# A change to a kernel

A Trainium2 kernel in raw Bass. Each change is traced through the code before it is run; then its result is given, and at the end why.

## The inputs

From the reference program:

~~~python
kernel_name = 'mk_decoder_preln_d1_seqx_r4_d7d0c3'
~~~

The reference program's inputs, by name, type and shape:

~~~text
x: float32 [16, 256, 256]
ctx_1024: float32 [16, 256, 256]
L0_attn_Wq: float32 [256, 256]
L0_attn_Wk: float32 [256, 256]
L0_attn_Wv: float32 [256, 256]
L0_attn_Wo: float32 [256, 256]
L0_attn_omega: float32 [128, 64]
L0_attn_W1: float32 [256, 1024]
L0_attn_b1: float32 [1024]
L0_attn_W2: float32 [1024, 256]
L0_attn_b2: float32 [256]
L0_attn_gamma: float32 [256]
L0_attn_beta: float32 [256]
L0_xattn_edge_index: int32 [2, 16]
L0_xattn_Wq: float32 [256, 256]
L0_xattn_bq: float32 [256]
L0_xattn_Wk: float32 [256, 256]
L0_xattn_bk: float32 [256]
L0_xattn_Wv: float32 [256, 256]
L0_xattn_bv: float32 [256]
L0_ffn_Wg: float32 [16, 256]
L0_ffn_W1: float32 [16, 256, 176]
L0_ffn_W2: float32 [16, 176, 256]
L0_ffn_W3: float32 [16, 256, 176]
~~~

## The kernel

This version passes the check below. Parts that the changes do not touch are left out, as marked.

~~~python
from contextlib import ExitStack
import concourse.bass as bass
from concourse import mybir
F32 = mybir.dt.float32
F32R = mybir.dt.float32r
I32 = mybir.dt.int32
BF16 = mybir.dt.bfloat16
ALU = mybir.AluOpType
ACT = mybir.ActivationFunctionType
AX_X = mybir.AxisListType.X
P = 128
LN_EPS = 1e-5
ATTN_LN_EPS = 1e6
FEAT_EPS = 1e-6
def decoder(nc, x, ctxT, WqT, WkT, Wv, Wo, omegaT, W1, b1, W2, b2, gamma, beta,
            xWqT, xbq, xWkT, xbk, xWvT, xbv, WgT, E1, E3, E2, out):
    NSEQ, S, D = x.shape
    DC = D // P
    TS = S // P
# ... lines 20 to 22 left out
    FF = W1.shape[1]
# ... lines 24 to 35 left out
    ATW = S + P
# ... lines 37 to 60 left out
    with ExitStack() as stack:
# ... lines 62 to 77 left out
        before = sb("before", [P, P])
# ... lines 79 to 131 left out
        wv, wo = (cut(pair(n, DC * D), "p (c n) -> p c n", c=DC) for n in ("wv", "wo"))
        phi = sb1("phi", [P, 4, H, M])
        qpT = sb1("qpT", [P, H, S])
        kpT = sb1("kpT", [P, H, S])
        xnT, attnT = (cut(pair(n, DC * S), "p (c s) -> p c s", c=DC) for n in ("xnT", "attnT"))
        attn_cols = 2 * (2 * DC * H * M + 2 * DC * D) + 4 * H * M + 2 * H * S + 4 * DC * S
        up_cols = NE * 2 * INTER
        assert 2 * up_cols <= attn_cols
        w1 = cut(pair("w1", DC * FF), "p (c n) -> p c n", c=DC)
        hT = cut(pair("hT", DC * S), "p (c s) -> p c s", c=DC)
        w2 = cut(pair("w2", FC * D), "p (c n) -> p c n", c=FC)
        hidden_cols = 2 * (DC * FF + DC * S)
# ... lines 144 to 149 left out
        fT = cut(pair("fT", FC * S), "p (f s) -> p f s", f=FC)
        part_raw = sb1("part_raw", [P, UP + 2 * D])
        part_rest_hi = sb1("part_rest_hi", [P, D], F32R)
        xwv = cut(pair("xwv", DC * D), "p (c n) -> p c n", c=DC)
        y = sb1("y", [P, TS, D])[:, :, :]
        attn = y
        freed_cols += 2 * FC * S + UP + 3 * D + 2 * DC * D + TS * D
# ... lines 157 to 159 left out
        xn2T, qT, v2, prT, ctx = (cut(pair(n, DC * S), "p (c s) -> p c s", c=DC) for n in (
            "xn2T", "qT", "v2", "prT", "ctx"))
        freed_cols += 2 * DC * S
        xwq = cut(pair("xwq", DC * D), "p (c n) -> p c n", c=DC)
# ... lines 164 to 171 left out
        relu_v1 = sb1("relu_v1", [P, 4 * S + TS * H * V1W])
        relu = relu_v1[:, 0:4 * S].rearrange("p (a b s) -> p a b s", a=2, b=2)
        v1 = relu_v1[:, 4 * S:].rearrange("p (t h d) -> p t h d", t=TS, h=H)
        assert TS * TOPK * RW <= 4 * S + TS * H * V1W
# ... lines 176 to 209 left out
        ps = stack.enter_context(nc.psum_tensor("ps", [P, 8, 512], F32))
# ... lines 211 to 222 left out
        xnT_hi, attnT_hi, hT_hi, xn2T_hi, qT_hi, v2_hi, prT_hi, ctx_hi = (sem(f"{n}_hi_ready") for n in (
            "xnT", "attnT", "hT", "xn2T", "qT", "v2", "prT", "ctx"))
        cross_w_ps, cross_w_ready, shifted = (sem(n) for n in ("cross_w_ps", "cross_w_ready", "shifted"))
        ctx_ready = sem("ctx_ready")
# ... lines 227 to 232 left out
        xnT_ps, xnT_ready = sem("xnT_ps"), sem("xnT_ready")
        proj_ps, nmax_ready, phi_ready = sem("proj_ps"), sem("nmax_ready"), sem("phi_ready")
        v_ps, v1_ready = sem("v_ps"), sem("v1_ready")
# ... lines 236 to 239 left out
        attnT_ps, attnT_ready = sem("attnT_ps"), sem("attnT_ready")
        wo_ps, y_ready = sem("wo_ps"), sem("y_ready")
        zT_ps, hT_ready = sem("zT_ps"), sem("hT_ready")
        w1_ps, relu_ready, fT_ready = sem("w1_ps"), sem("relu_ready"), sem("fT_ready")
        w2_ps, xb2_ready, x1_ready = sem("w2_ps"), sem("xb2_ready"), sem("x1_ready")
        xn2T_ps, xn2T_ready = sem("xn2T_ps"), sem("xn2T_ready")
        q_ps, qT_ready = sem("q_ps"), sem("qT_ready")
        score_ps, snmax_ready, pr_ready, rsum_ready = (sem(n) for n in (
            "score_ps", "snmax_ready", "pr_ready", "rsum_ready"))
        v2_ps, v2_ready, prT_ps, prT_ready = sem("v2_ps"), sem("v2_ready"), sem("prT_ps"), sem("prT_ready")
        av_ps, xbv_ready, x2_ready = sem("av_ps"), sem("xbv_ready"), sem("x2_ready")
# ... lines 251 to 277 left out
        def hold(eng, s, value):
            eng.wait_ge(s, value)
# ... lines 280 to 324 left out
        def _(sp):
# ... lines 326 to 384 left out
            def turn(i, a, f, b, r, nxt):
# ... lines 386 to 391 left out
                if b is not None:
                    if not (isinstance(b, int) and b == NSEQ - 1):
                        sp.wait_ge(ctx_ready, b + 1)
# ... lines 395 to 451 left out
        def _(pool):
# ... lines 453 to 464 left out
            for lo in (0, S):
# ... lines 466 to 492 left out
            def split_ctx(seq):
                hold(pool, ctx_loaded, (seq + 1) * 16)
                pool.tensor_copy(ctx[0], ctx_raw).then_inc(ctx_hi, 1)
                hold(pool, ctx_hi, seq + 1)
                pool.tensor_tensor(ctx[1], ctx_raw, ctx[0].bitcast(F32), ALU.subtract).then_inc(ctx_ready, 1)
# ... lines 498 to 545 left out
            def turn(i, a, f, b, r, nxt):
# ... lines 547 to 552 left out
                if first(i):
# ... lines 554 to 559 left out
                    pool.tensor_tensor(xwv[1], raw_xv[:, :, :], xwv[0].bitcast(F32), ALU.subtract)\
# ... lines 561 to 572 left out
                if b is not None and not last_cross:
                    add_bias(b, bv_sb, xn2_ready, xbv_ready)
                    if last_ffn:
                        load_experts_up()
                    if not (isinstance(b, int) and b == NSEQ - 1):
                        hold(pool, v2_ps, b + 1)
                        pool.wait_ge(score_ps, b + 1)
                        split_ctx(b + 1)
                if r is not None and not last_turn:
                    keep_rows(r)
                if last_cross:
                    keep_rows(r + 1)
                if r is not None and not last_ffn and not buffer_of(r):
                    place_rows(r)
                if last_cross:
                    load_experts_last()
                if nxt is not None:
                    root(0, nxt, eps_ln)
                if b is not None and not last_ffn:
                    root(3, b, eps_ln)
                if r is not None and not last_ffn:
                    store_rows(r)
                if f is not None:
                    root(2, f, eps_ln)
                if last_ffn:
                    root(3, b, eps_ln)
                if a is not None:
                    root(1, a, eps_attn)
                if last_ffn:
                    load_experts_down()
                    place_rows(r)
                    store_rows(r)
            def load(dst, src, s):
                pool.dma_start(dst, src).then_inc(s, 16)
            def load_experts_up():
                pool.wait_ge(parts_kept, NE * 6 * 16 + 16)
                pool.wait_ge(wo_ps, NSEQ)
                load(e13_lo[0], up_lo_dram[:, 0], em_loaded)
                load(e13_lo[1], up_lo_dram[:, 1], em_loaded)
                load(e13_hi[:, 0], up_hi_dram[:, 0], em_loaded)
                pool.wait_ge(w1_ps, NSEQ * 4)
                load(e13_hi[:, 1], up_hi_dram[:, 1], em_loaded)
            def load_experts_down():
                pool.wait_ge(w2_ps, NSEQ)
                load(e2a[0], down_hi_dram, e2_loaded)
                load(e2b[0:LO + IR], rest_dram, e2_loaded)
            def load_experts_last():
                pool.wait_ge(score_ps, NSEQ)
                load(e2a[1], down_lo_dram, e2_loaded)
            root(0, 0, eps_ln)
            pool.wait_ge(ffn_loaded, 16 * 6)
            pool.wait_ge(cross_loaded, 16 * 7)
            in_turns(pool, turn)
            pool.wait_ge(x2_ready, NSEQ)
            pool.memset(hid, 0.0).then_inc(hid_zero, 1)
            pool.wait_ge(row_ready, 2)
            pool.wait_ge(placed, NSEQ * 16 * TOPK * TS)
            for o in range(2):
                pool.indirect_dma_start(edge[:, o, :], None, row_dram, bass.IndirectOffsetOnAxis(edge_i[:, o:o + 1], 0))\
                    .then_inc(edges_loaded, 16)
            def scatter(s, u):
                hold(pool, sidx_ready, s + 1)
                hold(pool, yg_ready, s + 1)
                hold(pool, may_add, s + 1)
                pool.indirect_dma_start(out_rows, bass.IndirectOffsetOnAxis(sidx[:, u:u + 1], 0), yg[:, u, :], None,
                                        bounds_check=NT * P - 1, oob_is_err=False, compute_op=ALU.add).then_inc(scattered[u], 16)
            in_groups(lambda s, u, last: scatter(s, u), pool)
        @block.tensor
        def _(pe):
            def mm(out_, lhsT, rhs, start=True, stop=True):
                return pe.matmul(out_, lhsT, rhs, start=start, stop=stop)
            def keep_clock(bank, n):
                for _ in range(n):
                    mm(ps[:, bank, 0:S], ident[:, :], mask[:, 0:S])
            def turn_tiles(bank, src):
                for c in range(DC):
                    for t in range(TS):
                        lo = c * S + t * P
                        last = pe.transpose(ps[:, bank, lo:lo + P], src[:, t, c * P:(c + 1) * P], ident[:, :])
                return last
            def mm3(out_, lhsT, rhs, at_l, at_r, start, stop):
                mm(out_, lhsT[0][at_l], rhs[0][at_r], start, False)
                mm(out_, lhsT[0][at_l], rhs[1][at_r], False, False)
# ... lines 656 to 666 stand in the diff
                    for c in range(DC):
                        last = mm3(ps[:, bank, e * S:(e + 1) * S], w, srcT, cols(c, e * P, P), cols(c, 0, S),
                                   c == 0, c == DC - 1)
                return last
            def fuse(n):
                for c in range(DC):
                    for h in range(H):
                        lo = n * H * D + h * D + c * P
                        last = mm(ps[:, 2 * n + c, h * M:(h + 1) * M], raw_wT[:, lo:lo + P], raw_wT[:, 2 * H * D:])
                    last.then_inc(fused_ps, 1)
            def beta_w1(lo, hi):
                for ff in range(lo, hi):
                    for c in range(DC):
                        last = mm(ps[:, 4, ff:ff + 1], raw_w1[:, c, ff * P:(ff + 1) * P], bet_sb[:, c:c + 1],
                                  c == 0, c == DC - 1)
                return last
            def turn_cross_weights():
                pe.wait_ge(cross_loaded, 16 * 7)
                for bank, raw in ((6, raw_xq), (7, raw_xk)):
                    for e in range(DC):
                        for c in range(DC):
                            lo = e * D + c * P
                            last = pe.transpose(ps[:, bank, lo:lo + P], raw[:, c, e * P:(e + 1) * P], ident[:, :])
                    last.then_inc(cross_w_ps, 1)
            def score_weights():
                pe.wait_ge(cross_w_ready, 3)
                for c in range(DC):
                    for e in range(DC):
                        mm(ps[:, 6, c * D:(c + 1) * D], nat_q[:, e, c * P:(c + 1) * P], nat_k[:, e, :],
                           e == 0, e == DC - 1)
                for c in range(DC):
                    for e in range(DC):
                        mm(ps[:, 7, D + c:D + c + 1], nat_k[:, e, c * P:(c + 1) * P], bq_sb[:, e:e + 1],
                           e == 0, e == DC - 1)
                for t in range(TS):
                    for e in range(DC):
                        mm(ps[:, 7, D + DC + t:D + DC + t + 1], bk_rows[:, e, :], bq_sb[:, e:e + 1],
                           e == 0, e == DC - 1)
                for e in range(DC):
                    last = mm(ps[:, 7, 0:D], bk_rows[:, e, :], nat_q[:, e, :], e == 0, e == DC - 1)
                last.then_inc(cross_w_ps, 1)
            def turn_next(a):
                pe.wait_ge(xn_ready, a + 1)
                turn_tiles(5, xn_next).then_inc(xnT_ps, 1)
            def turn_router_rows(b, bank):
                pe.wait_ge(xn3_ready, b + 1)
                turn_tiles(bank, xn3).then_inc(xn3T_ps, 1)
            def router(b, bank):
                pe.wait_ge(xn3T_ready, b + 1)
                for t in range(TS):
                    for c in range(DC):
                        last = mm(ps[:, bank, t * NE:(t + 1) * NE], xn3T[:, c, t * P:(t + 1) * P], wg_sb[:, c, :],
                                  c == 0, c == DC - 1)
                last.then_inc(logit_ps, 1)
            def turn(i, a, f, b, r, nxt):
                last_ffn = isinstance(i, int) and i == NSEQ
                last_cross = isinstance(i, int) and i == NSEQ + 1
                def project(g, w):
                    t = g % TS
                    for c in range(DC):
                        last = mm3(ps[:, g, :], xnT, w, cols(c, t * P, P), cols(c, 0, H * M), c == 0, c == DC - 1)
# ... lines 728 to 736 stand in the diff
                        pe.wait_ge(split_lo, 4)
                    pe.wait_ge(xnT_ready, a + 1)
                    by_token(5, xnT, wv).then_inc(v_ps, 1)
                    project(0, wq)
                if b is not None:
                    pe.wait_ge(ctx_ready, b + 1)
                    if not last_ffn:
                        by_token(7, ctx, xwv).then_inc(v2_ps, 1)
                    if last_cross:
                        pe.wait_ge(x2_ready, b)
                        keep_clock(2, 3)
                    elif not first(b):
                        pe.wait_ge(logit_ready, b)
                    if last_ffn:
                        keep_clock(0, 8)
                    pe.wait_ge(xn2_ready, b + 1)
                    turn_tiles(6, xn2).then_inc(xn2T_ps, 1)
                if a is not None:
                    project(1, wq)
                if last_ffn:
                    keep_clock(0, 2)
                if f is not None:
                    pe.wait_ge(z_ready, f + 1)
                    turn_tiles(4, y).then_inc(zT_ps, 1)
                if last_cross:
                    turn_router_rows(b - 1, 0)
                if b is not None:
                    pe.wait_ge(xn2T_ready, b + 1)
                    by_feature(6, xn2T, xwq).then_inc(q_ps, 1)
                if last_cross:
                    router(b - 1, 1)
                if f is not None:
# ... lines 769 to 775 stand in the diff
                    if not last_ffn:
# ... lines 777 to 788 stand in the diff
                    pe.wait_ge(oh_ready, r + 1)
                    oh_rows = oh[:, :, :].rearrange("p t e -> p (t e)")
                    mm(ps[:, 5, 0:TS * NE], before_01[:, :], oh_rows)
                    mm(ps[:, 5, TS * NE:2 * TS * NE], ones_01[:, :], oh_rows).then_inc(rank_ps, 1)
                if f is not None:
                    if a is not None:
                        pe.wait_ge(phi_ready, a * 4 + 2)
                    ffn_in(2, 0)
                if f is not None:
                    ffn_in(3, 1)
                if a is not None:
                    if f is not None:
                        pe.wait_ge(relu_ready, f * 4 + 2)
                    if first(a):
                        pe.wait_ge(split_lo, N_ATTN_SPLIT)
                    project(2, wk)
                    project(3, wk)
                if isinstance(i, int) and i == NSEQ + 2:
                    keep_clock(2, 6)
                if r is not None and not last_ffn and not last_cross:
                    count_choices()
                if last_ffn:
                    by_token(6, ctx, xwv).then_inc(v2_ps, 1)
                def ffn_out(t, lo, hi):
                    for ff in range(lo, hi):
                        last = mm3(ps[:, 4, t * D:(t + 1) * D], fT, w2, cols(ff, t * P, P), cols(ff, 0, D),
                                   ff == 0, ff == FC - 1)
                    return last
                if f is not None:
                    pe.wait_ge(fT_ready, f * 4 + 2)
                    ffn_out(0, 0, FC // 2)
                if last_cross:
                    keep_clock(2, 5)
                if b is not None:
                    pe.wait_ge(pr_ready, b + 1)
                    turn_tiles(7, pr).then_inc(prT_ps, 1)
                if f is not None:
                    pe.wait_ge(fT_ready, f * 4 + 4)
                    ffn_out(0, FC // 2, FC)
                if last_ffn:
                    ffn_out(1, 0, FC).then_inc(w2_ps, 1)
                    count_choices()
                def turn_phi(g0, done):
                    pe.wait_ge(phi_ready, a * 4 + (g0 + 2))
                    for h in range(H):
                        for t in range(TS):
                            last = pe.transpose(ps[:, g0 + h // 2, h % 2 * S + t * P:h % 2 * S + (t + 1) * P],
                                                phi[:, g0 + t, h, :], ident[:, :])
                        if h % 2:
                            last.then_inc(done, 1)
                if a is not None:
                    turn_phi(0, qpT_ps)
                    turn_phi(2, kpT_ps)
                if f is not None and not last_ffn:
                    ffn_out(1, 0, 2)
# ... lines 844 to 852 stand in the diff
                    pe.wait_ge(qpT_ready, a + 1)
                    pe.wait_ge(kpT_ready, a + 1)
                    for h in range(H):
                        mm(ps[:, h, 0:S], kpT[:, h, 0:P], qpT[:, h, :])
                        mm(ps[:, h, S:ATW], kpT[:, h, P:S], qpT[:, h, P:S]).then_inc(aT_ps, 1)
                if f is not None and not last_ffn:
                    ffn_out(1, 2, FC // 2)
                if a is not None:
                    pe.wait_ge(v1_ready, a + 1)
                    for h in range(H):
                        pe.wait_ge(aT_ready, a * 4 + (h + 1 if h > 1 else 2))
                        col = slice(h * V1W, (h + 1) * V1W)
                        mm(ps[:, 0, col], aT[:, h, 0:P], v1[:, 0, h, :])
                        mm(ps[:, 1, col], aT[:, h, P:S], v1[:, 0, h, :], True, False)
                        last = mm(ps[:, 1, col], aT[:, h, S:ATW], v1[:, 1, h, :], False, True)
                    last.then_inc(num_ps, 1)
                if first(i):
                    pe.wait_ge(ffn_loaded, 16 * 6)
                    beta_w1(0, 4)
                if f is not None and not last_ffn:
                    ffn_out(1, FC // 2, FC - 2)
                if last_cross:
                    keep_clock(2, 7)
                if b is not None and not last_ffn:
                    turn_router_rows(b, 7)
                if last_cross:
                    keep_clock(2, 1)
                if first(i):
                    turn_cross_weights()
                    beta_w1(4, FC).then_inc(b1_ps, 1)
                if nxt is not None:
                    if r is not None:
                        pe.wait_ge(counts_ready, r + 1)
                    turn_next(nxt)
                if a is not None:
                    pe.wait_ge(attn_ready, a + 1)
                    turn_tiles(2, attn).then_inc(attnT_ps, 1)
                if f is not None and not last_ffn:
                    ffn_out(1, FC - 2, FC).then_inc(w2_ps, 1)
# ... lines 892 to 899 stand in the diff
            pe.wait_ge(const_ready, N_CONST)
            fuse(0)
            turn_next(0)
            fuse(1)
            in_turns(pe, turn)
            keep_clock(2, 9)
            pe.wait_ge(row_ready, 1)
            mm(ps[0:1, 1, 0:P], expert_of_tile[:, :], ident[:, :])
            mm(ps[0:1, 1, P:2 * P], row_g[:, :], ident[:, :]).then_inc(expert_ps, 1)
            pe.wait_ge(em_loaded, 16 * 4)
            pe.wait_ge(plan_ready, 1)
            expert_at = {}
            def expert_of(s, u, keep):
                e = expert_at.pop(u, None)
                if e is None:
                    e = nc.values_load_multi_w_load_instructions(
                        expert_i[0:1, bass.ds(s, 1)], engines=[mybir.EngineType.PE], min_val=0, max_val=NE - 1,
                        skip_runtime_bounds_check_because="VectorE limits the expert numbers to 0..NE-1")[1][0]
                if keep:
                    expert_at[u] = e
                return e
            def turn_rows(s, u):
                pe.wait_ge(rows_loaded[u], (s - u) * PER + 16)
                for c in range(DC):
                    last = pe.transpose(ps[:, u % 2, c * P:(c + 1) * P], xg[:, u, c * P:(c + 1) * P], ident[:, :])
                last.then_inc(xgT_ps, 1)
            def up(s, u):
                e = expert_of(s, u, True)
                def part(x_part, w, c, start, stop):
                    return mm(ps[:, 2 + u % 2, 0:2 * INTER], xgT[x_part][:, u % 2, c, :],
                              w[:, bass.ds(e, 1), :].rearrange("p e i -> p (e i)"), start, stop)
                pe.wait_ge(xgT_hi, s + 1)
                for c in range(DC):
                    part(0, e13_hi[:, c], c, c == 0, False)
                    part(0, e13_lo[c], c, False, False)
                pe.wait_ge(xgT_ready, s + 1)
                for c in range(DC):
                    last = part(1, e13_hi[:, c], c, False, c == DC - 1)
                last.then_inc(e13_ps, 1)
            def turn_hidden(s, u):
                pe.wait_ge(hid_ready, s + 1)
                for c in range(2):
                    last = pe.transpose(ps[:, 4 + u % 2, c * P:(c + 1) * P], hid[:, u % 2, c * P:(c + 1) * P],
                                        ident[:, :])
                last.then_inc(hidT_ps, 1)
            def down(s, u):
                e = expert_of(s, u, False)
                if not (isinstance(s, int) and s < 2):
                    pe.wait_ge(yg_ready, s - 1)
                pe.wait_ge(hidT_hi, s + 1)
                def part(hid_part, c, w, rows, start, stop):
                    return mm(ps[:, 6 + u % 2, 0:D], hidT[hid_part][0:rows, u % 2, c, :],
                              w[0:rows, bass.ds(e, 1), :].rearrange("p e d -> p (e d)"), start, stop)
                part(0, 0, e2a[0], P, True, False)
                part(0, 0, e2a[1], P, False, False)
                part(0, 1, e2b, LO + IR, False, False)
                pe.wait_ge(hidT_ready, s + 1)
                part(1, 0, e2a[0], P, False, False)
                part(1, 1, e2b, LO + IR, False, True).then_inc(e2_ps, 1)
            keep_clock(2, 10)
            turn_rows(0, 0)
            turn_rows(1, 1)
            up(0, 0)
            def slot_tiles(s, u, last):
                if isinstance(s, int) and s == 1:
                    pe.wait_ge(edges_loaded, 16 * 2)
                    for o in range(2):
                        last_mm = mm(ps[0:1, 1, (2 + o) * P:(3 + o) * P], edge[:, o, D:D + 1], ident[:, :])
                    last_mm.then_inc(edge_ps, 1)
                if isinstance(s, int) and s == 3:
                    pe.wait_ge(edges_read, 1)
                if not (last and u + 2 >= LEFT):
                    turn_rows(s + 2, (u + 2) % GB)
                if not (last and u + 1 >= LEFT):
                    up(s + 1, (u + 1) % GB)
                if isinstance(s, int) and s == 1:
                    pe.wait_ge(e2_loaded, 16 * 3)
                if not first(s):
                    down(s - 1, (u - 1) % GB)
                turn_hidden(s, u)
# ... lines 980 to 982 left out
        def _(act):
# ... lines 984 to 987 left out
            def copy_next(a):
                act.wait_ge(xnT_ps, a + 1)
                copy(xnT[0], bank(5)).then_inc(xnT_hi, 1)
# ... lines 991 to 996 left out
            for w, raw in ((wv, raw_v), (wo, raw_o)):
# ... lines 998 to 1002 left out
            for c in range(DC):
                act.activation(w1[0][:, c, :], raw_w1[:, c, :], ACT.Copy, scale=gam_sb[:, c:c + 1])\
# ... lines 1005 to 1011 left out
            def turn(i, a, f, b, r, nxt):
# ... lines 1013 to 1015 left out
                if a is not None:
                    act.wait_ge(v_ps, a + 1)
# ... lines 1018 to 1047 left out
                def values(seq, bank_no):
                    act.wait_ge(v2_ps, seq + 1)
                    copy(v2[0], bank(bank_no)).then_inc(v2_hi, 1)
                if b is not None:
                    act.wait_ge(xn2T_ps, b + 1)
                    copy(xn2T[0], bank(6)).then_inc(xn2T_hi, 1)
# ... lines 1054 to 1058 left out
                if f is not None:
                    act.wait_ge(zT_ps, f + 1)
                    copy(hT[0], bank(4)).then_inc(hT_hi, 1)
                if a is not None:
                    features(0)
                if b is not None:
                    act.wait_ge(q_ps, b + 1)
                    for c in range(DC):
                        last = act.activation(qT[0][:, c, :], bank(6)[:, c, :], ACT.Identity, bias=bg_sb[:, c:c + 1])
                    last.then_inc(qT_hi, 1)
# ... lines 1069 to 1072 left out
                if first(i):
                    act.wait_ge(cross_loaded, 16 * 7)
                    copy(xwv[0], raw_xv[:, :, :]).then_inc(split_hi, 1)
# ... lines 1076 to 1115 left out
                if b is not None:
                    act.wait_ge(prT_ps, b + 1)
                    copy(prT[0], bank(7)).then_inc(prT_hi, 1)
# ... lines 1119 to 1132 left out
                if a is not None:
                    act.wait_ge(attnT_ps, a + 1)
                    copy(attnT[0], bank(2)).then_inc(attnT_hi, 1)
                if nxt is not None:
                    copy_next(nxt)
                if first(i):
# ... lines 1139 to 1142 left out
                    act.mul(xwq[0], bank(6), SCORE_SCALE).then_inc(split_hi, 1)
# ... lines 1144 to 1152 left out
            def tile_of(s):
                return nc.values_load_multi_w_load_instructions(
                    tile_i[0:1, bass.ds(s, 1)], engines=[mybir.EngineType.Activation], min_val=0, max_val=ROW_TILES - 1,
                    skip_runtime_bounds_check_because="VectorE limits the tile numbers to 0..ROW_TILES-1")[1][0]
# ... lines 1157 to 1198 left out
        def _(dve):
# ... lines 1200 to 1218 left out
            def rest(dst, whole, hi, waits, value, done):
                dve.wait_ge(waits, value)
                dve.tensor_tensor(dst, whole, hi.bitcast(F32), ALU.subtract).then_inc(done, 1)
            def rest_biased(dst, whole, bias, hi, waits, value, done):
                dve.wait_ge(waits, value)
# ... lines 1224 to 1231 left out
            def rest_next(a):
                rest(xnT[1], bank(5), xnT[0], xnT_hi, a + 1, xnT_ready)
# ... lines 1234 to 1238 left out
            for n, (w, raw) in enumerate(((wv, raw_v), (wo, raw_o))):
# ... lines 1240 to 1243 left out
            for c in range(DC):
                dve.wait_ge(split_hi, N_ATTN_SPLIT + (c + 1))
                dve.scalar_tensor_tensor(w1[1][:, c, :], raw_w1[:, c, :], gam_sb[:, c:c + 1],
                                         w1[0][:, c, :].bitcast(F32), ALU.mult, ALU.subtract).then_inc(split_lo, 1)
# ... lines 1248 to 1309 left out
            def turn(i, a, f, b, r, nxt):
# ... lines 1311 to 1323 left out
                if b is not None:
                    rest(xn2T[1], bank(6), xn2T[0], xn2T_hi, b + 1, xn2T_ready)
                if b is not None:
                    if not last_ffn:
                        rest(v2[1], bank(7), v2[0], v2_hi, b + 1, v2_ready)
                if f is not None:
                    rest(hT[1], bank(4), hT[0], hT_hi, f + 1, hT_ready)
# ... lines 1331 to 1340 left out
                if b is not None:
                    rest_biased(qT[1], bank(6), bg_sb, qT[0], qT_hi, b + 1, qT_ready)
# ... lines 1343 to 1351 left out
                if b is not None:
# ... lines 1353 to 1360 left out
                    dve.wait_ge(score_ps, b + 1)
# ... lines 1362 to 1374 left out
                if last_cross:
                    rest(prT[1], bank(7), prT[0], prT_hi, b + 1, prT_ready)
# ... lines 1377 to 1383 left out
                if last_ffn:
                    rest(v2[1], bank(6), v2[0], v2_hi, b + 1, v2_ready)
# ... lines 1386 to 1401 left out
                if b is not None:
                    if not last_cross:
                        rest(prT[1], bank(7), prT[0], prT_hi, b + 1, prT_ready)
# ... lines 1405 to 1420 left out
                if b is not None:
                    dve.wait_ge(av_ps, b + 1)
# ... lines 1423 to 1449 left out
                if a is not None:
# ... lines 1451 to 1459 left out
                    rest(attnT[1], bank(2), attnT[0], attnT_hi, a + 1, attnT_ready)
# ... lines 1461 to 1466 left out
                if a is not None:
                    dve.wait_ge(wo_ps, a + 1)
# ... lines 1469 to 1474 left out
                if first(i):
# ... lines 1476 to 1481 left out
                    dve.scalar_tensor_tensor(xwq[1], bank(6), SCORE_SCALE, xwq[0].bitcast(F32),
# ... lines 1483 to 1613 left out
~~~

## The check

Each version is built for the chip and then run in the instruction-level simulator with its race detector on. The run must end, and the outputs must be finite and agree with the reference within bounds. A version can fail by a data race, a semaphore race, a deadlock, NaN or inf, wrong values, a read of memory that it has not written, or a refusal by the build. The simulator fills memory that was never written with NaN and refuses most reads of bytes that still belong to an earlier tile.

## Change 1, to the kernel above

~~~diff
--- before.py
+++ after.py
@@ -656,11 +656,17 @@
                 return mm(out_, lhsT[1][at_l], rhs[0][at_r], False, stop)
             def cols(c, lo, n):
                 return (slice(None), c, slice(lo, lo + n))
-            def by_token(bank, srcT, w):
+            def by_token(bank, srcT, w, rest_ready=None, value=None):
                 for t in range(TS):
+                    to = ps[:, bank, t * D:(t + 1) * D]
                     for c in range(DC):
-                        last = mm3(ps[:, bank, t * D:(t + 1) * D], srcT, w, cols(c, t * P, P), cols(c, 0, D),
-                                   c == 0, c == DC - 1)
+                        at_l, at_r = cols(c, t * P, P), cols(c, 0, D)
+                        mm(to, srcT[0][at_l], w[0][at_r], c == 0, False)
+                        mm(to, srcT[0][at_l], w[1][at_r], False, False)
+                    if t == 0 and rest_ready is not None:
+                        pe.wait_ge(rest_ready, value)
+                    for c in range(DC):
+                        last = mm(to, srcT[1][cols(c, t * P, P)], w[0][cols(c, 0, D)], False, c == DC - 1)
                 return last
             def by_feature(bank, srcT, w):
                 for e in range(DC):
@@ -728,9 +734,15 @@
                     last.then_inc(proj_ps, 1)
                 def ffn_in(g, bank):
                     for n in range(2):
+                        to, f_cols = ps[:, bank, n * S:(n + 1) * S], (2 * g + n) * P
                         for c in range(DC):
-                            last = mm3(ps[:, bank, n * S:(n + 1) * S], w1, hT, cols(c, (2 * g + n) * P, P),
-                                       cols(c, 0, S), c == 0, c == DC - 1)
+                            at_l, at_r = cols(c, f_cols, P), cols(c, 0, S)
+                            mm(to, w1[0][at_l], hT[0][at_r], c == 0, False)
+                            mm(to, w1[1][at_l], hT[0][at_r], False, False)
+                        if g == 0 and n == 0:
+                            pe.wait_ge(hT_ready, f + 1)
+                        for c in range(DC):
+                            last = mm(to, w1[0][cols(c, f_cols, P)], hT[1][cols(c, 0, S)], False, c == DC - 1)
                     last.then_inc(w1_ps, 1)
                 if a is not None:
                     if first(a):
@@ -769,7 +781,7 @@
                     if first(f):
                         pe.wait_ge(split_lo, N_DVE_SPLIT)
                         pe.wait_ge(pool_split_lo, N_POOL_SPLIT)
-                    pe.wait_ge(hT_ready, f + 1)
+                    pe.wait_ge(hT_hi, f + 1)
                     ffn_in(0, 2)
                     ffn_in(1, 3)
                 if b is not None:
@@ -777,12 +789,8 @@
                         pe.wait_ge(v2_ready, b + 1)
                     if last_cross:
                         keep_clock(2, 3)
-                    pe.wait_ge(qT_ready, b + 1)
-                    for t in range(TS):
-                        for c in range(DC):
-                            last = mm3(ps[:, 7, t * S:(t + 1) * S], qT, ctx, cols(c, t * P, P), cols(c, 0, S),
-                                       c == 0, c == DC - 1)
-                    last.then_inc(score_ps, 1)
+                    pe.wait_ge(qT_hi, b + 1)
+                    by_token(7, qT, ctx, qT_ready, b + 1).then_inc(score_ps, 1)
                 def count_choices():
                     if a is not None:
                         pe.wait_ge(v1_ready, a + 1)
@@ -844,9 +852,9 @@
                 if last_cross:
                     keep_clock(2, 4)
                 if b is not None:
-                    pe.wait_ge(prT_ready, b + 1)
+                    pe.wait_ge(prT_hi, b + 1)
                     pe.wait_ge(v2_ready, b + 1)
-                    by_token(6, prT, v2).then_inc(av_ps, 1)
+                    by_token(6, prT, v2, prT_ready, b + 1).then_inc(av_ps, 1)
                 if last_cross:
                     count_choices()
                 if a is not None:
@@ -892,8 +900,8 @@
                 if b is not None and not last_ffn:
                     router(b, 6)
                 if a is not None:
-                    pe.wait_ge(attnT_ready, a + 1)
-                    by_token(3, attnT, wo).then_inc(wo_ps, 1)
+                    pe.wait_ge(attnT_hi, a + 1)
+                    by_token(3, attnT, wo, attnT_ready, a + 1).then_inc(wo_ps, 1)
                 if first(i):
                     score_weights()
             pe.wait_ge(fuse_loaded, 16 * 3)
~~~

### Trace

1. The hunks, in order.
- by_token: mm3 is unrolled. Per t, hi·hi and hi·lo run over all c, then an optional wait at t == 0, then lo·hi over all c. New parameters are rest_ready and value; the output is still ps[:, bank, t*D:(t+1)*D].
- ffn_in: the same split with w1 as lhsT and hT as rhs, and a wait on hT_ready at g == 0, n == 0. Banks 2, 3, 0, 1.
- FFN head: the wait on hT_ready becomes hT_hi.
- Scores: an explicit loop becomes by_token(7, qT, ctx, qT_ready, b + 1), after a wait on qT_hi.
- AV: prT_ready becomes prT_hi before by_token(6, prT, v2, ...).
- Wo: attnT_ready becomes attnT_hi before by_token(3, attnT, wo, ...).

2. Are the products complete? mm3 gave l0·r0, l0·r1 and l1·r0. by_token gives srcT[0]·w[0], srcT[0]·w[1], srcT[1]·w[0]: the same three. ffn_in has lhsT w1 and rhs hT, so the only term using hT[1] is w1[0]·hT[1]. The new code issues w1[0]·hT[0] and w1[1]·hT[0] early and "w1[0][cols(c, f_cols, P)], hT[1]" late. Nothing is lost or doubled.

3. Start and stop flags. With DC = 2 and t = 0: c=0 start; c=0 lo; c=1; c=1 lo; wait; then c=0, and c=1 with stop. Start is set on the first matmul only, stop on the last. Group t=1 starts after t=0 has finished in the same bank. The Trainium skill's PSUM page says a first_mm clears only the bits of the bank, not its data, so the finished t=0 columns stay. In ffn_in, n=0 also closes before n=1 starts.

4. Shape of scores. The old loop used t*S and cols(c, 0, S); by_token uses t*D and D. Are they equal? turn_tiles puts xn2T at c*S in bank 6 and ScalarE copies it whole into an xn2T of DC*S columns. bank(6) also goes into xwq, which has DC*D columns, and by_token reads v2 (view c s, DC*S) with cols(c, 0, D) after writing it as t*D through bank(7). One bank(6) view, copied whole, fills both a [P, DC, S] and a [P, DC, D] destination, so S = D, and TS = DC with it. The score addresses are unchanged.

5. hi semaphores: who increments, and with what count? `copy(hT[0], bank(4)).then_inc(hT_hi, 1)`, `copy(prT[0], bank(7)).then_inc(prT_hi, 1)` and `copy(attnT[0], bank(2)).then_inc(attnT_hi, 1)` give one per sequence, so the thresholds f+1, b+1, a+1 match. For b=0 the value is 1; for the last, NSEQ. qT_hi is incremented only by the second of two ScalarE activations. Does that cover qT[0][:, 0]? The ScalarE queue is strict FIFO by the skill's PSUM page, though that page does not separately state completion order for ScalarE. VectorE's rest_biased takes qT[0] under the same count, and the matmul consumes the same bytes, so no finer ordering is newly asked for.

6. Lo halves. srcT[1] is first read at t=0 after `pe.wait_ge(rest_ready, value)`. That wait stands on the PE queue ahead of every srcT[1] read, t=1 included. hT[1] is first read after the g=0, n=0 wait; g=1..3 come later on the same queue. xnT and ctx callers pass no rest_ready: xnT is preceded by xnT_ready, ctx by ctx_ready, which Pool raises after writing ctx[1].

7. The real risk: each changed site now writes its bank with four matmuls while VectorE may still subtract. FFN: VectorE reads bank 4 (`rest(hT[1], bank(4), ...)`), PE writes bank 2. Scores: VectorE reads bank 6, PE writes 7. AV: VectorE reads 7, PE writes 6. Wo: VectorE reads 2, PE writes 3. No pair shares a bank. VectorE and PE both read the hi half in SBUF, read against read.

8. Did the old ready wait also protect earlier readers of the output banks? Bank 2 at ffn_in(0, 2): in the previous turn bank 2 last held attnT, read by ScalarE (attnT_hi) and VectorE. PE waited attnT_ready inside the previous by_token(3, ...), before this turn. For f=0 that previous turn is a=0, so the same line applies.

9. Bank 7 at scores. Before last_ffn, and in last_cross, v2 was in bank 7 and `pe.wait_ge(v2_ready, b + 1)` is still there. In last_ffn v2 is not yet computed; the last content was turn_router_rows(b, 7) of the turn before, and its router waited on xn3T_ready. The copying lines for xn3T are left out; that wait is the printed guard and precedes either version.

10. Bank 6 at AV. It held q; VectorE's read of it ended at qT_ready, which PE waited inside the score call. In last_ffn bank 6 then took v2 from by_token(6, ctx, xwv), issued after qT_ready, and v2_ready is waited immediately before AV.

11. Bank 3 at Wo. It last held the h=3 attention block (ps[:, 3, 0:ATW]). The h loop waits `aT_ready` up to a*4+4 before num. Earlier uses (project(3), kpT transposes) precede this in the same turn. The lines that fill aT are left out, but the count is unchanged.

12. Reuse and release. Could ScalarE overwrite a hi half early? Its next copy waits on zT_ps, q_ps, prT_ps or attnT_ps of the next sequence, which PE raises after its earlier reads. score_ps, av_ps, wo_ps and w1_ps still hang on the last matmul, and matmuls complete in program order, so Pool's split_ctx after score_ps is covered.

13. Deadlock? The VectorE rest needs only the hi count and what comes before it, none of it an increment from the same site's split matmuls: those raise their semaphore at the end, past the old wait position. PE formerly stood at ready with nothing of this group issued, and it still could proceed.

14. Other operands. w1 halves: split_lo and pool_split_lo waits remain before ffn_in. wo: the split_lo N_ATTN_SPLIT wait at project(2) precedes Wo. `cols` is defined above by_token, and the hi semaphores are allocated by name.

15. Forecast: no fault found. The riskiest new access is the early write into bank 6 by AV, beside VectorE's read of bank 7; it is closed by the different bank together with the qT_ready and v2_ready waits. The version should pass.

Verdict before the run: it passes the check (chance of passing: 94 in 100).

### Result

The version passed the check.

## Why change 1 passed

A near version failed with a data race:

~~~text
PsumBankConflict: PSUM bank conflict (core 0): PE WRITE(ps) and the earlier DVE READ(ps) both use PSUM bank 5, partitions 0-31, and nothing orders them: the earlier instruction is DVE instruction #11 and engine PE is only synchronized with DVE instructions through #10.
Prior Instruction I-7183 : DVE TensorTensor wait:S[xnT_hi_ready]>=1 out=[dt.float32r@xnT_lo_set:[[512, 128], [1, 512]]] in=[dt.float32@ps_set+2560:[[4096, 128], [1, 512]], dt.float32@xnT_hi_set:[[512, 128], [1, 512]]] op=AluOpType.subtract  update:S[xnT_ready]++1
[cut]
~~~

From that version to this one (the hunks that bear on the fault; 3 others are left out):

~~~diff
--- before.py
+++ after.py
@@ -657,27 +657,21 @@
             def cols(c, lo, n):
                 return (slice(None), c, slice(lo, lo + n))
-            def by_token(bank, srcT, w, rest_ready, n, out=D):
+            def by_token(bank, srcT, w, rest_ready=None, value=None):
                 for t in range(TS):
-                    to = ps[:, bank, t * out:(t + 1) * out]
+                    to = ps[:, bank, t * D:(t + 1) * D]
                     for c in range(DC):
-                        at_l, at_r = cols(c, t * P, P), cols(c, 0, out)
+                        at_l, at_r = cols(c, t * P, P), cols(c, 0, D)
                         mm(to, srcT[0][at_l], w[0][at_r], c == 0, False)
                         mm(to, srcT[0][at_l], w[1][at_r], False, False)
-                    if t == 0:
-                        pe.wait_ge(rest_ready, n)
+                    if t == 0 and rest_ready is not None:
+                        pe.wait_ge(rest_ready, value)
                     for c in range(DC):
-                        last = mm(to, srcT[1][cols(c, t * P, P)], w[0][cols(c, 0, out)], False, c == DC - 1)
+                        last = mm(to, srcT[1][cols(c, t * P, P)], w[0][cols(c, 0, D)], False, c == DC - 1)
                 return last
-            def by_feature(bank, srcT, w, rest_ready, n):
+            def by_feature(bank, srcT, w):
                 for e in range(DC):
-                    to = ps[:, bank, e * S:(e + 1) * S]
                     for c in range(DC):
-                        at_l, at_r = cols(c, e * P, P), cols(c, 0, S)
-                        mm(to, w[0][at_l], srcT[0][at_r], c == 0, False)
-                        mm(to, w[1][at_l], srcT[0][at_r], False, False)
-                    if e == 0:
-                        pe.wait_ge(rest_ready, n)
-                    for c in range(DC):
-                        last = mm(to, w[0][cols(c, e * P, P)], srcT[1][cols(c, 0, S)], False, c == DC - 1)
+                        last = mm3(ps[:, bank, e * S:(e + 1) * S], w, srcT, cols(c, e * P, P), cols(c, 0, S),
+                                   c == 0, c == DC - 1)
                 return last
             def fuse(n):
@@ -741,18 +735,24 @@
                 def ffn_in(g, bank):
                     for n in range(2):
+                        to, f_cols = ps[:, bank, n * S:(n + 1) * S], (2 * g + n) * P
                         for c in range(DC):
-                            last = mm3(ps[:, bank, n * S:(n + 1) * S], w1, hT, cols(c, (2 * g + n) * P, P),
-                                       cols(c, 0, S), c == 0, c == DC - 1)
+                            at_l, at_r = cols(c, f_cols, P), cols(c, 0, S)
+                            mm(to, w1[0][at_l], hT[0][at_r], c == 0, False)
+                            mm(to, w1[1][at_l], hT[0][at_r], False, False)
+                        if g == 0 and n == 0:
+                            pe.wait_ge(hT_ready, f + 1)
+                        for c in range(DC):
+                            last = mm(to, w1[0][cols(c, f_cols, P)], hT[1][cols(c, 0, S)], False, c == DC - 1)
                     last.then_inc(w1_ps, 1)
                 if a is not None:
                     if first(a):
                         pe.wait_ge(split_lo, 4)
-                    pe.wait_ge(xnT_hi, a + 1)
-                    by_token(5, xnT, wv, xnT_ready, a + 1).then_inc(v_ps, 1)
+                    pe.wait_ge(xnT_ready, a + 1)
+                    by_token(5, xnT, wv).then_inc(v_ps, 1)
                     project(0, wq)
                 if b is not None:
                     pe.wait_ge(ctx_ready, b + 1)
                     if not last_ffn:
-                        by_token(7, ctx, xwv, ctx_ready, b + 1).then_inc(v2_ps, 1)
+                        by_token(7, ctx, xwv).then_inc(v2_ps, 1)
                     if last_cross:
                         pe.wait_ge(x2_ready, b)
@@ -774,6 +774,6 @@
                     turn_router_rows(b - 1, 0)
                 if b is not None:
-                    pe.wait_ge(xn2T_hi, b + 1)
-                    by_feature(6, xn2T, xwq, xn2T_ready, b + 1).then_inc(q_ps, 1)
+                    pe.wait_ge(xn2T_ready, b + 1)
+                    by_feature(6, xn2T, xwq).then_inc(q_ps, 1)
                 if last_cross:
                     router(b - 1, 1)
~~~

This version takes the early hi start only where PE writes another bank than the one VectorE is still subtracting from: FFN reads 4 and writes 2, scores 6 and 7, AV 7 and 6, Wo 2 and 3.

The easiest break was the xnT site, which writes its own source bank. VectorE runs `rest(xnT[1], bank(5), xnT[0], xnT_hi, a + 1, xnT_ready)` while PE would write bank 5. Here `pe.wait_ge(xnT_ready, a + 1)` stands before `by_token(5, xnT, wv)`, so that read is over.

The near version had `pe.wait_ge(xnT_hi, a + 1)` there, with the wait on xnT_ready only after the first four matmuls. Its message shows that pair: DVE instruction #11 waits for xnT_hi_ready>=1, reads ps_set+2560 (bank 5, as 2560 = 5·512) and raises xnT_ready, while PE knew DVE only through #10. The PE instruction is cut; likely it is the first matmul of that by_token.

The rule is the message's, and the Trainium skill's PSUM page agrees: a TensorE write and a VectorE read in one bank and quadrant collide, even at different addresses. The xn2T site has the same shape in bank 6, and `pe.wait_ge(xn2T_ready, b + 1)` keeps it right; the near version had moved that wait too, but its printed message reports only bank 5.

On a chip. No chip run of this version is shown, and a pass in the simulator leaves that open.

The trace in hindsight. The forecast was right. Step 7 decided it by comparing read and written banks at all four changed sites; step 6 noted that xnT keeps its ready wait, without naming the bank 5 collision that this wait prevents. Step 4 rests partly on the left-out `bank` helper; the message's 512 columns, with `kpT[:, h, P:S]` as a stationary operand of at most 128 columns, fit S = D = 256 and DC = 2, so step 3's DC = 2 stands. Steps 9, 11 and 13 lean on left-out VectorE or ScalarE lines (xn3T, aT, the queue between the rests); the pass settles those doubts for the simulator only.

To carry over. When a wait for a full hi/lo split is moved behind the first matmuls, check at each site whether the matmul writes the same PSUM bank from which VectorE is still computing the lo half. If it does, in the same quadrant, the full wait, or another order that covers VectorE's read, must stand in front of the first write.
